# A change to a kernel

A Trainium2 kernel in raw Bass. Each change is traced through the code before it is run; then its result is given, and at the end why.

## The inputs

From the reference program:

~~~python
kernel_name = 'mk_perceiver_d2_seqx_r4_5b85a5'
~~~

The reference program's inputs, by name, type and shape:

~~~text
x: float32 [64, 64, 256]
ctx_1024: float32 [64, 256, 256]
mask_BxS2_ik0: int32 [64, 256]
L0_xattn_Wq: float32 [256, 256]
L0_xattn_bq: float32 [256]
L0_xattn_Wk: float32 [256, 256]
L0_xattn_bk: float32 [256]
L0_xattn_Wv: float32 [256, 256]
L0_xattn_bv: float32 [256]
L0_xattn_Wo: float32 [256, 256]
L0_xattn_bo: float32 [256]
L0_attn_context: float32 [2, 512, 192]
L0_attn_Wq: float32 [256, 1024]
L0_attn_Wk: float32 [192, 1024]
L0_attn_Wv: float32 [192, 1024]
L0_attn_Wout: float32 [1024, 256]
L0_attn_bout: float32 [256]
L0_ffn_ew: float32 [6, 3]
L0_ffn_act_w: float32 [6]
L0_ffn_We: float32 [20, 256, 256]
L0_ffn_be: float32 [20, 256]
L0_ffn_Wq: float32 [6, 256, 256]
L0_ffn_Wk: float32 [6, 256, 256]
L0_ffn_Wv: float32 [6, 256, 256]
L0_ffn_Wo: float32 [6, 256, 256]
L0_ffn_ln_g: float32 [256]
L0_ffn_ln_b: float32 [256]
L1_attn_A: float32 [16]
L1_attn_W_b: float32 [16, 256]
L1_attn_b_b: float32 [16]
L1_attn_W_c: float32 [256, 16]
L1_attn_b_c: float32 [256]
L1_attn_D: float32 [256]
L1_attn_W_t: float32 [1, 256]
L1_attn_b_t: float32 [1]
L1_attn_W_o: float32 [256, 256]
L1_attn_b_o: float32 [256]
L1_ffn_W_fc: float32 [1024, 256]
L1_ffn_b_fc: float32 [1024]
L1_ffn_A_fc: float32 [16, 256]
L1_ffn_B_fc: float32 [1024, 16]
L1_ffn_W_proj: float32 [256, 1024]
L1_ffn_b_proj: float32 [256]
L1_ffn_A_proj: float32 [16, 1024]
L1_ffn_B_proj: float32 [256, 16]
~~~

## The kernel

This version passes the check below. Parts that the changes do not touch are left out, as marked.

~~~python
from contextlib import ExitStack
import concourse.bass as bass
from concourse import mybir
F32 = mybir.dt.float32
I32 = mybir.dt.int32
ALU = mybir.AluOpType
ACT = mybir.ActivationFunctionType
AX = mybir.AxisListType
RMAX = bass.bass_isa.ReduceOp.max
P = 128
B, S, D = 64, 64, 256
TOK = B * S
CTX = 256
DH = D // P
BLK = 512
SUB = BLK // P
NBLK = TOK // BLK
LN_EPS = 1e-5
CELL_EPS = 1e-6
def rows(start, size):
    return bass.ds(start, size)
# ... lines 22 to 25 left out
    def sb(self, name, shape, dt=F32):
        return self.ctx.enter_context(self.nc.sbuf_tensor(f"{self.stage}_{name}", shape, dt))
    def ps(self, name, shape):
        return self.ctx.enter_context(self.nc.psum_tensor(f"{self.stage}_{name}", shape, F32))
    def sem(self, name):
        self.sems.append(self.nc.alloc_semaphore(f"{self.stage}_{name}"))
        return self.sems[-1]
# ... lines 33 to 52 left out
    def __init__(self, mem, const, bank_pair, name="", eps="eps"):
        self.ident, self.mhalf, self.eps = const["ident"], const["mhalf"], const[eps]
# ... lines 55 to 66 left out
        self.turned = mem.sem(name + "turned")
# ... lines 68 to 103 left out
def pairs(eng, step, peel=True):
# ... lines 105 to 111 left out
def block_rows(x):
    return x.rearrange("(s p) d -> p s d", p=P)
def stage_masked_attention(nc, mem, const, x_in, ctx_in, mask_in, W_q, b_q, W_k, b_k, W_v, b_v, W_o, b_o, x_out):
    HEADS, DIM = 16, 16
    HALF_HEADS = P // DIM
    PAIRS = HEADS // 2
    KT = CTX // P
    UNITS = TOK // P
    STEPS = PAIRS
    PER_BATCH = STEPS // 2
    ROW, ROWS = 4, 2 * DIM
    GROUPS = 2 * DH
    SCALE = DIM ** -0.5
    SHUT = 1e20 * SCALE
    HI, LO = 0, 1
    PASSES = ((HI, HI), (HI, LO), (LO, HI))
    F32R = mybir.dt.float32r
    ident, mhalf = const["ident"], const["mhalf"]
# ... lines 130 to 152 left out
    xnT = mem.sb("xnT", [P, DH, P])
    w_kv = mem.sb("w_kv", [P, 2, 2, DH, D], F32R)
    ctxT = mem.sb("ctxT", [P, 2, DH, 2 * CTX], F32R)
    qT = mem.sb("qT", [P, 2, DH, 2, S], F32R)
# ... lines 157 to 159 left out
    prob = mem.sb("prob", [P, 2, PAIRS, CTX])
    row_min = mem.sb("row_min", [P, 2, PAIRS])
    ones = mem.sb("ones", [P, ROWS])
    probT = mem.sb("probT", [P, PER_BATCH, 2, KT, P])
    parity = mem.sb("parity", [P, 2])
    o_sb = mem.sb("o", [P, 2, DH, 2, S])
    oT = mem.sb("oT", [P, DH, P])
# ... lines 167 to 170 left out
    w_lo = mem.sem("w_lo")
# ... lines 172 to 186 left out
    q_hi = mem.sem("q_hi")
# ... lines 188 to 196 left out
    exp_done = mem.sem("exp_done")
    turn_ready = mem.sem("turn_ready")
# ... lines 199 to 201 left out
    inv_ready = mem.sem("inv_ready")
# ... lines 203 to 206 left out
    y_ready = mem.sem("y_ready")
    y_stored = [mem.sem(f"y_stored{i}") for i in range(2)]
    block = mem.block()
    W_LOADS = 8
    Q, K, V, O = range(4)
# ... lines 212 to 325 left out
    def _(pe):
# ... lines 327 to 396 left out
        def turn_probs(u, t):
            g = u * STEPS + t
            b, s = t // PER_BATCH, t % PER_BATCH
            pe.wait_ge(exp_done, g + 1)
            if t > 0 or positive(u):
                pe.wait_ge(turn_copied, g)
            for i in range(2):
                for kt in range(KT):
                    mm = pe.transpose(turn[:, (i * KT + kt) * P:(i * KT + kt + 1) * P], prob[:, b, s * 2 + i, kt * P:(kt + 1) * P], ident[:, :])
            mm.then_inc(turn_ready, 1)
        def attend(u, k, j):
# ... lines 408 to 413 left out
            for what in (VALUE, SUM):
                at = (what * DH + hf) * P
# ... lines 416 to 478 left out
    def _(act):
# ... lines 480 to 495 left out
        def copy_q(v_):
# ... lines 497 to 499 left out
            for oh in range(DH):
                ins = act.activation(qT[:, HI, oh].rearrange("p b q -> p (b q)"), ring[1][:, oh * P:(oh + 1) * P], ACT.Identity, bias=bias[:, Q, oh:oh + 1])
# ... lines 502 to 508 left out
        def exp(u, t):
            b, s = t // PER_BATCH, t % PER_BATCH
            act.wait_ge(min_found, u * STEPS + t + 1)
            for i in range(2):
                p = s * 2 + i
                ins = act.activation(prob[:, b, p, :], prob[:, b, p, :], ACT.Exp, bias=row_min[:, b, p:p + 1], scale=-1.0)
            ins.then_inc(exp_done, 1)
# ... lines 516 to 520 left out
        def store(u, k):
            act.wait_ge(y_ready, u + 1)
            act.dma_start(x_out[rows(u * P, P), :], x_res[:, k, :]).then_inc(y_stored[k], 16)
# ... lines 524 to 572 left out
    def _(dve):
# ... lines 574 to 581 left out
        def find_min(u, k, t):
            g = u * STEPS + t
            b, s = t // PER_BATCH, t % PER_BATCH
            if s == 0:
                if b == 0:
                    dve.wait_ge(shut_ready, u + 1)
                if positive(u):
                    dve.wait_ge(turn_ready, (u - 1) * STEPS + (b + 1) * PER_BATCH)
                dve.wait_ge(score_ready, u * 2 + b + 1)
                dve.memset(score_cell[:, :], 0.0)
            for i in range(2):
                p = s * 2 + i
                ins = dve.tensor_tensor_reduce(prob[:, b, p, :], score[p % ROW][:, p // ROW * CTX:(p // ROW + 1) * CTX],
                                               shut[:, k, b].rearrange("p t r -> p (t r)"), 1.0, 3.4e38, ALU.add, ALU.min,
                                               row_min[:, b, p:p + 1])
            ins.then_inc(min_found, 1)
        def copy_turned(u, t):
            dve.wait_ge(turn_ready, u * STEPS + t + 1)
            if t >= PER_BATCH or positive(u):
                dve.wait_ge(heads_ready, u * GROUPS + t // 2 - 1)
            dve.tensor_copy(probT[:, t % PER_BATCH].rearrange("p i k q -> p (i k q)"), turn[:, :]).then_inc(turn_copied, 1)
        def low(dst, src, hi):
            return dve.tensor_tensor(dst, src, hi.bitcast(F32), ALU.subtract)
        def low_biased(dst, src, b, hi):
            return dve.scalar_tensor_tensor(dst, src, b, hi.bitcast(F32), ALU.add, ALU.subtract)
        def q_lo(v_):
            dve.wait_ge(q_hi, v_ + 1)
            for oh in range(DH):
                lo, hi = (qT[:, part, oh].rearrange("p b q -> p (b q)") for part in (LO, HI))
                ins = low_biased(lo, ring[1][:, oh * P:(oh + 1) * P], bias[:, Q, oh:oh + 1], hi)
            ins.then_inc(q_copied, 1)
        def k_lo(v_, k, oh):
            dve.wait_ge(k_hi, v_ * DH + oh + 1)
            low_biased(kT[:, k, LO, oh, :], ring[oh][:, :], bias[:, K, oh:oh + 1], kT[:, k, HI, oh, :]).then_inc(k_copied, 1)
        def ctx_lo(v_, h):
            dve.wait_ge(ctx_hi, v_ * DH + h + 1)
            low(ctxT[:, LO, h, :], ring[h][:, :], ctxT[:, HI, h, :]).then_inc(in_copied, 1)
        def pick(u, b):
# ... lines 620 to 623 left out
            for what in (VALUE, SUM):
                ins = dve.tensor_scalar(o_sb[:, what, :, b, :], src[:, what, :, 0, :], parity[:, 0:1], None, ALU.mult)
            ins.then_inc(o_picked, 1)
            dve.wait_ge(o_picked, u * 4 + b * 2 + 1)
            for what in (VALUE, SUM):
                ins = dve.scalar_tensor_tensor(o_sb[:, what, :, b, :], src[:, what, :, 1, :], parity[:, 1:2], o_sb[:, what, :, b, :],
                                               ALU.mult, ALU.add)
            ins.then_inc(o_picked, 1)
        def invert(u):
            dve.wait_ge(o_picked, (u + 1) * 4)
            sums = o_sb[:, SUM].rearrange("p h b q -> p (h b q)")
            dve.reciprocal(sums, sums).then_inc(inv_ready, 1)
        def finish(u, k):
            dve.wait_ge(bias_added, u + 1)
            dve.wait_ge(y_mm, u + 2)
            dve.tensor_tensor(x_res[:, k, :], ring[0][:, 0:D], x_res[:, k, :], ALU.add).then_inc(y_ready, 1)
# ... lines 640 to 668 left out
        dve.tensor_reduce(parity[:, :], head_mask[:, :].rearrange("p (r o) -> p o r", o=2), AX.X, ALU.add).then_inc(prep_step, 1)
# ... lines 670 to 672 left out
        low(w_kv[:, :, LO].rearrange(merge), wT[:, K:V + 1].rearrange(merge), w_kv[:, :, HI].rearrange(merge)).then_inc(w_lo, 1)
        for h in range(DH):
            ctx_lo(0, h)
        dve.tensor_copy(oT[:, :, :], bias[:, V, :].unsqueeze(2).to_broadcast([P, DH, P])).then_inc(prep_step, 1)
        q_lo(0)
        dve.wait_ge(y_mm, 1)
        dve.tensor_tensor(out_bias[:, :], heads[:, 0:D], out_bias[:, :], ALU.add).then_inc(prep_step, 1)
# ... lines 680 to 689 left out
def stage_wide_attention(nc, mem, const, x_in, context, W_q, W_k, W_v, W_out, b_out, x_out):
    CD = context.shape[2]
    KEYS = context.shape[0] * context.shape[1]
    HEADS, DIM = W_q.shape[1] // P, P
    KB = KEYS // P
    CP, CT = CD // 2, 2
    SHARP = 1.5 * DIM ** -0.5
    HALF = BLK // 2
    UNITS = HEADS * NBLK
    POOL_BIASES = NBLK - SUB
    FIRST_QUERY, FIRST_SCORES = 2, (4, 5)
    W_LOADS = 4 * 16
    KV = 4
# ... lines 703 to 712 stand in the diff
    cT = mem.sb("cT", [CP, CT, KEYS])
    out_bias = mem.sb("out_bias", [P, D])
    w_qo = mem.sb("w_qo", [P, 2, 2 * D])
# ... lines 716 to 730 stand in the diff
    mean_var = mem.sb("mean_var", [P, NBLK * SUB, 2])
    var_eps = mem.sb("var_eps", [P, NBLK * SUB])
    neg_mean = mem.sb("neg_mean", [P, NBLK * SUB])
    rstd = mem.sb("rstd", [P, NBLK * SUB])
    shift = mem.sb("shift", [P, NBLK * SUB])
    c_loaded = mem.sem("c_loaded")
# ... lines 737 to 751 left out
    w_lo = mem.sem("w_lo")
    kv_ready = mem.sem("kv_ready")
    kv_hi = mem.sem("kv_hi")
    kv_lo = mem.sem("kv_lo")
    q_ready = mem.sem("q_ready")
    q_hi = mem.sem("q_hi")
    q_lo = mem.sem("q_lo")
    score_ready = mem.sem("score_ready")
    max_found = mem.sem("max_found")
# ... lines 761 to 770 stand in the diff
    y_ready = mem.sem("y_ready")
# ... lines 772 to 782 stand in the diff
        unit(0, 0, 0, 0, "first")
        with eng.Fori(0, HEADS // 2 - 1) as pair:
            head(pair, 0, False)
            head(pair, 1, False)
        head(HEADS // 2 - 1, 0, False)
        head(HEADS // 2 - 1, 1, True)
    def head_and_unit(pair, par, n):
        h = pair * 2 + par
        return h, h * NBLK + n
    def kv_dst(par, i, part):
        if i < 2:
            return kT[:, par, part, i * 512:(i + 1) * 512]
# ... lines 795 to 804 stand in the diff
            col = rows((pair * 2 + par) * DIM, DIM)
            for at, w in ((0, W_k), (1, W_v)):
                sp.dma_start(w_kv[:, par, at, :, :], w[:, col].rearrange("(t p) i -> p t i", p=CP)).then_inc(w_loaded[par], 16)
            sp.dma_start(w_qo[:, par, 0:D].rearrange("p (t i) -> p t i", i=DIM),
                         W_q[:, col].rearrange("(t p) i -> p t i", p=P)).then_inc(w_loaded[par], 16)
            sp.dma_start(w_qo[:, par, D:2 * D], W_out[col, :]).then_inc(w_loaded[par], 16)
        sp.dma_start(c_sb, context.rearrange("b m c -> (b m) c").rearrange("(t p) c -> p t c", p=P)).then_inc(c_loaded, 16)
        for n in range(NBLK):
            if (n + 1) * SUB > NBLK * SUB - KB:
                sp.wait_ge(c_turned, CT * (KEYS // 512))
            sp.dma_start(x_all[:, n * SUB:(n + 1) * SUB, :], block_rows(x_in[n * BLK:(n + 1) * BLK, :])).then_inc(x_loaded[n], 16)
# ... lines 816 to 829 stand in the diff
        def rstd_of(n):
            at = slice(n * SUB, (n + 1) * SUB)
            pool.wait_ge(var_ready, n + 1)
            pool.tensor_scalar(neg_mean[:, at], mean_var[:, at, 0], -1.0, None, ALU.mult).then_inc(var_step, 1)
            pool.tensor_tensor(var_eps[:, at], mean_var[:, at, 1], const["eps"][:, 0:SUB], ALU.add).then_inc(var_step, 1)
            pool.wait_ge(var_step, n * 3 + 2)
            pool.tensor_tensor(rstd[:, at], var_eps[:, at], const["mhalf"][:, 0:SUB], ALU.pow).then_inc(var_step, 1)
            pool.wait_ge(var_step, n * 3 + 3)
            pool.tensor_tensor(shift[:, at], neg_mean[:, at], rstd[:, at], ALU.mult).then_inc(shift_ready, 1)
        def add_bias(n):
# ... lines 840 to 860 stand in the diff
            if i < 2:
                for c in range(CT):
                    mm = pe.matmul(bank, w_kv[:, par, 0, c, :], cT[:, c, i * 512:(i + 1) * 512], start=(c == 0), stop=(c == CT - 1))
            else:
                for k in range(KB // 2):
                    kb = (i - 2) * (KB // 2) + k
                    for c in range(CT):
                        mm = pe.matmul(bank[:, k * DIM:(k + 1) * DIM], cT[:, c, kb * P:(kb + 1) * P], w_kv[:, par, 1, c, :],
                                       start=(c == 0), stop=(c == CT - 1))
            mm.then_inc(kv_ready, 1)
# ... lines 871 to 877 stand in the diff
            for half in range(KEYS // 512):
                for i, (a, b) in enumerate(PASSES):
# ... lines 880 to 903 stand in the diff
        def project_out(half, hf, par):
            pe.wait_ge(o_lo, half + 1)
            for s in range(2):
                for i, (a, b) in enumerate(PASSES):
                    mm = pe.matmul(misc_ps[:, s * D:(s + 1) * D], oT[:, hf, a, s * P:(s + 1) * P], w_qo_split[:, par, b, D:2 * D],
                                   start=(i == 0), stop=(i == 2))
            mm.then_inc(y_ready, 1)
        def unit(pair, par, n, u_par, edge):
            h, u = head_and_unit(pair, par, n)
            g = u * SUB
# ... lines 914 to 924 stand in the diff
                    if s == 2:
                        pe.wait_ge(q_lo, u + 2)
# ... lines 927 to 946 stand in the diff
                        pe.wait_ge(w_lo, h + 2)
                    query(behind, 0 if edge == "close" else n + 1)
        pe.wait_ge(c_loaded, 16)
        for c in range(CT):
            for i in range(KEYS // 512):
                for t in range(4):
                    mm = pe.transpose(score[0:CP, c, (i * 4 + t) * P:(i * 4 + t + 1) * P], c_sb[:, i * 4 + t, c * CP:(c + 1) * CP],
                                      ident[:, :])
                mm.then_inc(c_turned, 1)
        pe.wait_ge(c_copied, CT * (KEYS // 512))
        pe.wait_ge(w_loaded[0], W_LOADS)
        for i in range(KV):
            kv(0, i, first_bank(i))
        for n in range(NBLK):
            pe.wait_ge(xn_ready, n + 1)
            for t in range(DH):
                if n:
                    pe.wait_ge(xn_lo, (n - 1) * DH + t + 1)
# ... lines 965 to 983 stand in the diff
            project_out(half, hf, 1)
    @block.scalar
    def _(act):
        def weights_hi(head, par):
# ... lines 988 to 1024 stand in the diff
            act.activation(cT[:, c, at:at + 512], score[0:CP, c, at:at + 512], ACT.Copy).then_inc(c_copied, 1)
        def normalise(n):
            act.wait_ge(shift_ready, n + 1)
            if n >= 2:
                act.wait_ge(xn_turned, (n - 1) * DH)
            for s in range(SUB):
                at = n * SUB + s
                ins = act.activation(xn[:, n % 2, s, :], x_all[:, at, :], ACT.Identity, bias=shift[:, at:at + 1], scale=rstd[:, at:at + 1])
            ins.then_inc(xn_ready, 1)
# ... lines 1034 to 1051 stand in the diff
    @block.vector
    def _(dve):
        def low(dst, src, hi):
            return dve.tensor_tensor(dst, src, hi.bitcast(F32), ALU.subtract)
        def weights_lo(count, par):
            dve.wait_ge(w_hi, count)
# ... lines 1058 to 1105 stand in the diff
                        dve.wait_ge(xn_ready, NBLK)
                    x = x_all[:, (POOL_BIASES + s) * SUB:(POOL_BIASES + s + 1) * SUB, :]
                    dve.tensor_tensor(x, x, out_bias[:, :].unsqueeze(1).to_broadcast([P, SUB, D]), ALU.add).then_inc(bias_added, 1)
            if edge == "first":
                dve.wait_ge(bias_added, NBLK)
        def turned_lo(n):
            for t in range(DH):
                dve.wait_ge(xn_hi, n * DH + t + 1)
                block = slice(n * BLK, (n + 1) * BLK)
                low(xnT[:, LO, t, block], turn_ps[t][:, :], xnT[:, HI, t, block]).then_inc(xn_lo, 1)
        def stats_of(n):
            dve.wait_ge(x_loaded[n], 16)
            for s in range(n * SUB, (n + 1) * SUB):
                ins = dve.bn_stats(stats[:, s, :], x_all[:, s, :])
            ins.then_inc(stats_ready, 1)
            dve.wait_ge(stats_ready, n + 1)
# ... lines 1122 to 1146 stand in the diff
    EDGES = W_e.shape[0]
    ROW = HEADS // DH
    GROUPS = SUB * DH
    SCALE = DIM ** -0.5
    ITER = NBLK // 2
    ident = const["ident"]
    edge, source = [], []
    first_edge = 0
    for c in range(NODES):
        n_src = min(c + 1, PREV)
        edge.append((first_edge + n_src - 1, first_edge, first_edge + n_src // 2))
# ... lines 1158 to 1162 left out
    HI, LO = 0, 1
    PASSES = ((HI, HI), (HI, LO), (LO, HI))
    F32R = mybir.dt.float32r
    MAT = DH * D
# ... lines 1167 to 1189 left out
    qT = mem.sb("qT", [P, DH, BLK])
    kT = mem.sb("kT", [P, DH, BLK])
    v = mem.sb("v", [P, 2, SUB, 2, P])
    prob = mem.sb("prob", [P, 2, ROW, BLK])
    row_max = mem.sb("row_max", [P, ROW, GROUPS])
    row_sum = mem.sb("row_sum", [P, ROW, GROUPS])
    inv_sum = mem.sb("inv_sum", [P, ROW, GROUPS])
    probT = mem.sb("probT", [P, ROW, BLK])
    oT = mem.sb("oT", [P, 2, DH, BLK], F32R)
# ... lines 1199 to 1232 left out
    exp_done = mem.sem("exp_done")
    summed = mem.sem("summed")
    inv_ready = mem.sem("inv_ready")
    prob_ready = mem.sem("prob_ready")
    res_ready = mem.sem("res_ready")
    z_step = mem.sem("z_step")
    y_ready = mem.sem("y_ready")
    y_stored = [mem.sem(f"y_stored{i}") for i in range(2)]
# ... lines 1241 to 1248 left out
    def raw_w(c, m):
        buf, at = (raw_places[0], m) if c % 2 == 0 else (raw_places[1 + m // 4], m % 4)
# ... lines 1251 to 1257 left out
    def half(h):
# ... lines 1259 to 1263 left out
    def raw_here(eng, c):
        eng.wait_ge(raw_loaded[c % 2], 16 * RAW * (c // 2 + 1))
# ... lines 1266 to 1269 left out
    PROJ_ROUND = (2 * NODES - 2) * PROJ_SLOT + 2 * PROJ_LAST
# ... lines 1271 to 1333 left out
    def _(pe):
# ... lines 1335 to 1339 left out
        for c in range(NODES):
            raw_here(pe, c)
            for f in range(3):
# ... lines 1343 to 1350 left out
                for oh in range(DH):
                    at = n * DH + oh
# ... lines 1353 to 1402 left out
        def scores(use, proj):
# ... lines 1404 to 1415 left out
        def turn_probs(use, a, r, X):
            pe.wait_ge(prob_ready, a * ROW + r + 1)
            dst = ring_bank(use + T_AT + r, T_AT + r)
            for s in range(SUB):
                mm = pe.transpose(dst[:, s * P:(s + 1) * P], prob[:, X, r, s * P:(s + 1) * P], ident[:, :])
            mm.then_inc(ring_ready, 1)
# ... lines 1422 to 1445 left out
        def add_output(a):
            for ih in range(DH):
                pe.wait_ge(attended_lo, a * DH + ih + 1)
                for oh in range(DH):
                    for j, (a_, b_) in enumerate(PASSES):
                        mm = pe.matmul(acc[oh][:, :], weight(a_, OUT_AT, ih, half(oh)), oT[:, b_, ih, :], start=False,
                                       stop=(ih == DH - 1 and j == 2))
                    if ih == DH - 1:
                        mm.then_inc(acc_ready, 1)
# ... lines 1455 to 1561 left out
        def exp(a, r, X):
            act.wait_ge(subtracted, a * ROW + r + 1)
            act.activation(prob[:, X, r, :], prob[:, X, r, :], ACT.Exp, scale=SCALE).then_inc(exp_done, 1)
# ... lines 1565 to 1578 left out
        def store(i, X):
            act.wait_ge(y_ready, i * 2 + X + 1)
            act.dma_start(block_rows(x_out[rows((i * 2 + X) * BLK, BLK), :]), x_res[:, X]).then_inc(y_stored[X], 16)
# ... lines 1582 to 1641 left out
    def _(dve):
# ... lines 1643 to 1648 left out
        def low(dst, src, hi, bias=None):
            if bias is None:
                return dve.tensor_tensor(dst, src, hi.bitcast(F32), ALU.subtract)
            return dve.scalar_tensor_tensor(dst, src, bias, hi.bitcast(F32), ALU.add, ALU.subtract)
# ... lines 1653 to 1731 left out
        def body(i, last):
            for c, X in slots():
# ... lines 1734 to 1764 left out
                if c in (3, 4) and X == 0 and not last:
                    Y = c - 3
# ... lines 1767 to 1771 left out
def stage_context_attention(nc, mem, const, x_in, ctx_in, x_out):
    PAIR = 2 * S
    UNITS = TOK // PAIR
    NBUF = 8
    KT = CTX // P
    ident, mhalf = const["ident"], const["mhalf"]
# ... lines 1778 to 1785 left out
    xnT = mem.sb("xnT", [P, 2, DH, P])
    ctxT = mem.sb("ctxT", [P, 2, DH, 2 * CTX])
    row_max = mem.sb("row_max", [P, 2])
    neg_max = mem.sb("neg_max", [P, 2])
    prob = mem.sb("prob", [P, 2, CTX])
    row_sum = mem.sb("row_sum", [P, 2])
    inv_sum = mem.sb("inv_sum", [P, 2])
    probT = mem.sb("probT", [P, 2, KT, P])
# ... lines 1794 to 1805 left out
    turned = mem.sem("turned")
# ... lines 1807 to 1810 left out
    max_ready = mem.sem("max_ready")
    exp_done = mem.sem("exp_done")
# ... lines 1813 to 1815 left out
    inv_ready = mem.sem("inv_ready")
    y_ready = mem.sem("y_ready")
    y_stored = [mem.sem(f"y_stored{i}") for i in range(2)]
# ... lines 1819 to 1841 left out
        def store(u, k):
            pool.wait_ge(var_ready, u + 1)
            pool.tensor_tensor(var_eps[:, k % 2, :], mean_var[:, k, 1:2], const["eps"][:, 0:1], ALU.add).then_inc(eps_added, 1)
            pool.wait_ge(eps_added, u + 1)
            pool.tensor_tensor(rstd[:, k, :], var_eps[:, k % 2, :], mhalf[:, 0:1], ALU.pow).then_inc(rstd_ready, 1)
# ... lines 1847 to 1875 left out
        def turn_probs(u, k):
            j = k % 2
            pe.wait_ge(exp_done, u + 1)
            if exists(u, k, -1):
                pe.wait_ge(probT_copied, u)
            for t in range(KT):
                mm = pe.transpose(probT_ps[:, t * P:(t + 1) * P], prob[:, j, t * P:(t + 1) * P], ident[:, :])
            mm.then_inc(probT_ready, 1)
# ... lines 1884 to 1924 left out
        def exp(u, k):
            j = k % 2
            act.wait_ge(max_ready, u + 1)
            if exists(u, k, -2):
                act.wait_ge(probT_ready, u - 1)
                act.wait_ge(inv_ready, u - 1)
            act.activation(prob[:, j, :], score[j][:, 0:CTX], ACT.Exp, bias=neg_max[:, j:j + 1],
                           accum_out=row_sum[:, j:j + 1]).then_inc(exp_done, 1)
# ... lines 1933 to 1940 left out
        def store(u, k):
            act.wait_ge(y_ready, u + 1)
            act.dma_start(x_out[rows(u * PAIR, PAIR), :], y_sb[:, k % 2, :]).then_inc(y_stored[k % 2], 16)
# ... lines 1944 to 1968 left out
        def find_max(u, k):
            j = k % 2
            dve.wait_ge(score_ready, u + 1)
            dve.tensor_reduce(row_max[:, j:j + 1], score[j][:, 0:CTX], AX.X, ALU.max).then_inc(max_found, 1)
            dve.wait_ge(max_found, u + 1)
            if exists(u, k, -2):
                dve.wait_ge(exp_done, u - 1)
            dve.tensor_scalar(neg_max[:, j:j + 1], row_max[:, j:j + 1], -1.0, None, ALU.mult).then_inc(max_ready, 1)
# ... lines 1977 to 2006 left out
    ident = const["ident"]
    bank = [mem.ps(f"bank{i}", [P, 512]) for i in range(8)]
# ... lines 2009 to 2025 left out
    x_all = mem.sb("x_all", [P, NBLK * SUB, D])
    xnT = mem.sb("xnT", [P, 2, DH, BLK])
# ... lines 2028 to 2046 left out
    y_ready = mem.sem("y_ready")
    y_stored = mem.sem("y_stored")
# ... lines 2049 to 2145 left out
        def store(n):
            act.wait_ge(y_ready, (n + 1) * 2)
            act.dma_start(block_rows(x_out[rows(n * BLK, BLK), :]), of_block(n)).then_inc(y_stored, 16)
# ... lines 2149 to 2179 left out
        def stats_of(n):
            if isinstance(n, int) and n < EARLY:
                dve.wait_ge(x_loaded[n], 16)
            else:
                dve.wait_ge(rest_loaded, 16)
            norm.vector_stats(dve, n, of_block(n))
# ... lines 2186 to 2219 left out
def stage_ffn(nc, mem, const, x_in, W_fc, b_fc, A_fc, B_fc, W_proj, b_proj, A_proj, B_proj, x_out):
# ... lines 2221 to 2227 left out
    HI, LO = 0, 1
    PASSES = ((HI, HI), (HI, LO), (LO, HI))
    F32R = mybir.dt.float32r
    ident = const["ident"]
    bank = [mem.ps(f"bank{i}", [P, 512]) for i in range(8)]
# ... lines 2233 to 2245 left out
    scale = mem.sb("scale", [P, 2])
    inv_scale = mem.sb("inv_scale", [P, 2])
    x_all = mem.sb("x_all", [P, NBLK * SUB, D])
    w_split = {"fc": mem.sb("ws_fc", [P, 2, DH, F], F32R), "proj": mem.sb("ws_proj", [P, 2, FT, D], F32R)}
    xnT = mem.sb("xnT", [P, 2, DH, BLK], F32R)
# ... lines 2251 to 2266 left out
    w_lo = mem.sem("w_lo")
# ... lines 2268 to 2272 left out
    y_ready = mem.sem("y_ready")
    y_stored = mem.sem("y_stored")
# ... lines 2275 to 2303 left out
    TURNS = list(turns())
# ... lines 2305 to 2431 left out
        def store(n, j, first, last):
            act.wait_ge(y_ready, (n + 1) * 2)
            act.dma_start(block_rows(x_out[rows(n * BLK, BLK), :]), of_block(n)).then_inc(y_stored, 16)
# ... lines 2435 to 2457 left out
        def find_max(m):
            dve.wait_ge(w_loaded[NAMES[m]], 16)
            dve.tensor_reduce(amax[:, m:m + 1], flat(w[NAMES[m]]), AX.X, ALU.max, apply_absolute_value=True).then_inc(max_found, 1)
# ... lines 2461 to 2483 left out
        def low(dst, src, hi):
            return dve.tensor_tensor(dst, src, hi.bitcast(F32), ALU.subtract)
# ... lines 2486 to 2540 left out
        mem = Memory(nc, outer, "const")
        const = {"ident": mem.sb("ident", [P, P])} | {n: mem.sb(n, [P, 8]) for n in ("mhalf", "eps", "eps_cell")}
# ... lines 2543 to 2560 left out
~~~

## The check

Each version is built for the chip and then run in the instruction-level simulator with its race detector on. The run must end, and the outputs must be finite and agree with the reference within bounds. A version can fail by a data race, a semaphore race, a deadlock, NaN or inf, wrong values, a read of memory that it has not written, or a refusal by the build. The simulator fills memory that was never written with NaN and refuses most reads of bytes that still belong to an earlier tile. The race detector takes semaphore waits and drains, with what follows from them, as order. Queue order serves between TensorE's matmuls and transposes, except in the row-tile case below; on another engine it does not order a compute instruction's write after an earlier compute instruction's read, whatever the distance. It also counts as data races, when nothing orders them, two engines on one PSUM bank and 32-partition quadrant, reads included; two matmuls from different row tiles of one tiling mode into one bank and quadrant; and two Pool instructions in which different Q7 cores both read or both write the same 16 partitions, the cores being counted from each operand's start partition. A wait on an engine's compute instruction covers its earlier compute instructions. Most reads of SBUF or PSUM bytes last written under another tensor's name are refused, padding included.

## Change 1, to the kernel above

~~~diff
--- before.py
+++ after.py
@@ -703,10 +703,14 @@
     HI, LO = 0, 1
     PASSES = ((HI, HI), (HI, LO), (LO, HI))
     F32R = mybir.dt.float32r
+    F16 = mybir.dt.float16
+    LIFT = 15 * 0.6931471805599453
+    V_TOP = 2.0 ** 14
     ident = const["ident"]
     score = mem.ps("score", [P, 2, KEYS])
     turn_ps = [mem.ps(f"turn{i}", [P, 512]) for i in range(2)]
     pv_ps = mem.ps("pv", [P, 2, HALF])
+    kv_ps, query_ps = turn_ps
     misc_ps = mem.ps("misc", [P, 512])
     x_all = mem.sb("x_all", [P, NBLK * SUB, D])
     xnT = mem.sb("xnT", [P, 2, DH, TOK], F32R)
@@ -716,15 +720,22 @@
     w_qo_split = mem.sb("w_qo_split", [P, 2, 2, 2 * D], F32R)
     w_kv = mem.sb("w_kv", [CP, 2, 2, CT, DIM])
     kT = mem.sb("kT", [P, 2, 2, KEYS], F32R)
-    v = mem.sb("v", [P, 2, 2, KB, DIM], F32R)
+    v = mem.sb("v", [P, 2, 2, KB, DIM], F16)
     qT = mem.sb("qT", [P, 2, 2, BLK], F32R)
     row_max = mem.sb("row_max", [P, 2])
     neg_max = mem.sb("neg_max", [P, 2])
-    row_sum = mem.sb("row_sum", [P, 2])
-    inv_sum = mem.sb("inv_sum", [P, 2])
+    row_sum = mem.sb("row_sum", [P, 2, SUB])
+    inv_sum = mem.sb("inv_sum", [P, 2, SUB])
     prob = mem.sb("prob", [P, 2, KEYS])
-    probT = mem.sb("probT", [P, 2, 2, KB, HALF], F32R)
+    parts = mem.sb("parts", [P, 2, 2 * KEYS], F16)
+    probT = mem.sb("probT", [P, 2, 2, 2, 2 * KB, P], F16)
+    top = mem.sb("top", [P, 2])
+    all_top = mem.sb("all_top", [P, 2])
+    bound = mem.sb("bound", [P, 1])
+    v_down = mem.sb("v_down", [P, 1])
+    v_up = mem.sb("v_up", [P, 1])
     oT = mem.sb("oT", [P, 2, 2, HALF], F32R)
+    w_v_all = prob[0:CP]
     c_sb = x_all[:, NBLK * SUB - KB:NBLK * SUB, 0:CD]
     xn = prob[:, :, :].rearrange("p x (s d) -> p x s d", d=D)
     stats = mem.sb("stats", [P, NBLK * SUB, 6])
@@ -761,10 +772,14 @@
     max_ready = mem.sem("max_ready")
     exp_done = mem.sem("exp_done")
     inv_ready = mem.sem("inv_ready")
-    prob_ready = mem.sem("prob_ready")
-    turn_ready = mem.sem("turn_ready")
-    turn_hi = mem.sem("turn_hi")
-    turn_lo = mem.sem("turn_lo")
+    part_hi = mem.sem("part_hi")
+    part_lo = mem.sem("part_lo")
+    turned = [mem.sem(f"turned{s}") for s in range(SUB)]
+    w_v_loaded = mem.sem("w_v_loaded")
+    top_set = mem.sem("top_set")
+    top_found = mem.sem("top_found")
+    top_shared = mem.sem("top_shared")
+    v_scaled = mem.sem("v_scaled")
     pv_ready = mem.sem("pv_ready")
     o_hi = mem.sem("o_hi")
     o_lo = mem.sem("o_lo")
@@ -772,11 +787,15 @@
     y_added = mem.sem("y_added")
     y_stored = mem.sem("y_stored")
     block = mem.block()
-    def walk(eng, unit):
+    def walk(eng, unit, last_head_unrolled=False):
         def head(pair, par, last):
-            with eng.Fori(0, NBLK // 2 - 1) as i:
-                for j in (1, 2):
-                    unit(pair, par, i * 2 + j, j % 2, "mid")
+            if last and last_head_unrolled:
+                for n in range(1, NBLK - 1):
+                    unit(pair, par, n, n % 2, "mid")
+            else:
+                with eng.Fori(0, NBLK // 2 - 1) as i:
+                    for j in (1, 2):
+                        unit(pair, par, i * 2 + j, j % 2, "mid")
             unit(pair, par, NBLK - 1, 1, "last" if last else "close")
             if not last:
                 unit(pair + par, 1 - par, 0, 0, "open")
@@ -795,10 +814,6 @@
         return v[:, par, part, (i - 2) * (KB // 2):(i - 1) * (KB // 2), :].rearrange("p k d -> p (k d)")
     def first_bank(i):
         return score[:, i // 2, i % 2 * 512:(i % 2 + 1) * 512]
-    def turned_dst(s, bank, part):
-        return probT[:, s // 2, part, bank * (KB // 2):(bank + 1) * (KB // 2), s % 2 * P:(s % 2 + 1) * P]
-    def turned_src(bank):
-        return turn_ps[bank][:, :].rearrange("p (k q) -> p k q", q=P)
     @block.sync
     def _(sp):
         def weights(pair, par):
@@ -816,14 +831,33 @@
             if n == 0:
                 weights(0, 0)
                 sp.dma_start(out_bias[:, :], b_out.partition_broadcast(P)).then_inc(bias_loaded, 16)
+            if n == 1:
+                sp.dma_start(w_v_all, W_v.rearrange("(t p) i -> p t i", p=CP)).then_inc(w_v_loaded, 16)
         weights(0, 1)
-        with sp.Fori(1, HEADS // 2) as pair:
-            for par in range(2):
-                sp.wait_ge(y_ready, (pair * 2 + par - 1) * (2 * NBLK))
-                weights(pair, par)
-        with sp.Fori(0, NBLK) as n:
+        def turn_probs(u, u_par, s):
+            hf = s // 2
+            sp.wait_ge(part_lo, u * SUB + s + 1)
+            if not isinstance(u, int) or u >= 1:
+                sp.wait_ge(turned[s], u * 16)
+            if not isinstance(u, int) or u >= 1:
+                sp.wait_ge(pv_ready, u * 2 - 1 + hf)
+            sp.dma_start_transpose(out=probT[:, u_par, hf, s % 2], in_=parts[:, s % 2, :]).then_inc(turned[s], 16)
+        def unit(pair, par, n, u_par, edge):
+            h, u = head_and_unit(pair, par, n)
+            for s in range(SUB):
+                turn_probs(u, u_par, s)
+            if edge == "close" and not (isinstance(h, int) and h + 2 >= HEADS):
+                sp.wait_ge(w_lo, h + 1)
+                sp.wait_ge(kv_lo, (h + 1) * KV)
+                weights(pair + 1, par)
+            if isinstance(h, int) and h == HEADS - 1 and isinstance(n, int) and n >= 2:
+                store(n - 2)
+        def store(n):
             sp.wait_ge(y_added, n * 2 + ((HEADS - 1) * NBLK + 1) * 2)
-            sp.dma_start(block_rows(x_out[rows(n * BLK, BLK), :]), x_all[:, rows(n * SUB, SUB), :]).then_inc(y_stored, 16)
+            sp.dma_start(block_rows(x_out[n * BLK:(n + 1) * BLK, :]), x_all[:, n * SUB:(n + 1) * SUB, :]).then_inc(y_stored, 16)
+        walk(sp, unit, last_head_unrolled=True)
+        for n in (NBLK - 2, NBLK - 1):
+            store(n)
         sp.wait_ge(y_stored, 16 * NBLK)
     @block.gpsimd
     def _(pool):
@@ -840,21 +874,26 @@
             pool.wait_ge(xn_ready, n + 1)
             x = x_all[:, n * SUB:(n + 1) * SUB, :]
             pool.tensor_tensor(x, x, out_bias[:, :].unsqueeze(1).to_broadcast([P, SUB, D]), ALU.add).then_inc(bias_added, 1)
-        for n in range(NBLK - 1):
+        for n in range(2):
+            rstd_of(n)
+        for m in range(2):
+            pool.wait_ge(top_found, m + 1)
+            pool.partition_all_reduce(all_top[:, m:m + 1], top[:, m:m + 1], P, RMAX).then_inc(top_shared, 1)
+        for n in range(2, NBLK - 1):
             rstd_of(n)
         pool.wait_ge(bias_loaded, 16)
         add_bias(0)
         rstd_of(NBLK - 1)
         for n in range(1, POOL_BIASES):
             add_bias(n)
-        def scale_probs(g, s):
-            pool.wait_ge(inv_ready, g + 1)
-            pool.tensor_tensor(prob[:, s, :], prob[:, s, :], inv_sum[:, s:s + 1].to_broadcast([P, KEYS]), ALU.mult).then_inc(prob_ready, 1)
-        scale_probs(0, 0)
+        def take_rest(g, s):
+            pool.wait_ge(part_hi, g + 1)
+            pool.tensor_tensor(parts[:, s, KEYS:2 * KEYS], prob[:, s, :], parts[:, s, 0:KEYS], ALU.subtract).then_inc(part_lo, 1)
+        take_rest(0, 0)
         with pool.Fori(0, UNITS * SUB // 2 - 1) as i:
             for s in range(2):
-                scale_probs(i * 2 + s + 1, 1 - s)
-        scale_probs(UNITS * SUB - 1, 1)
+                take_rest(i * 2 + s + 1, 1 - s)
+        take_rest(UNITS * SUB - 1, 1)
     @block.tensor
     def _(pe):
         def kv(par, i, bank):
@@ -871,7 +910,7 @@
         def query(par, n):
             for i, (a, b) in enumerate(PASSES):
                 for t in range(DH):
-                    mm = pe.matmul(misc_ps[:, :], w_qo_split[:, par, a, t * DIM:(t + 1) * DIM], xnT[:, b, t, rows(n * BLK, BLK)],
+                    mm = pe.matmul(query_ps[:, :], w_qo_split[:, par, a, t * DIM:(t + 1) * DIM], xnT[:, b, t, rows(n * BLK, BLK)],
                                    start=(i == 0 and t == 0), stop=(i == 2 and t == DH - 1))
             mm.then_inc(q_ready, 1)
         def scores(g, par, u_par, s):
@@ -880,24 +919,16 @@
                     mm = pe.matmul(score[:, s % 2, half * 512:(half + 1) * 512], qT[:, u_par, a, s * P:(s + 1) * P],
                                    kT[:, par, b, half * 512:(half + 1) * 512], start=(i == 0), stop=(i == 2))
             mm.then_inc(score_ready, 1)
-        def turn_probs(g, s, banks_used):
-            pe.wait_ge(prob_ready, g + 1)
-            for bank in range(2):
-                if banks_used:
-                    pe.wait_ge(turn_lo, g * 2 - 1 + bank)
-                for k in range(KB // 2):
-                    at = bank * (KB // 2) + k
-                    mm = pe.transpose(turn_ps[bank][:, k * P:(k + 1) * P], prob[:, s % 2, at * P:(at + 1) * P], ident[:, :])
-                mm.then_inc(turn_ready, 1)
-        def attend(half, hf, par, part, bank_used):
+        def attend(u, u_par, hf, par, part):
             if part == 0:
-                pe.wait_ge(turn_lo, half * 4 + 4)
-                if bank_used:
-                    pe.wait_ge(o_lo, half)
+                for s in range(2):
+                    pe.wait_ge(turned[hf * 2 + s], u * 16 + 16)
+                if not isinstance(u, int) or u >= 1:
+                    pe.wait_ge(o_lo, u * 2 - 1 + hf)
             for k in range(KB // 2):
                 kb = part * (KB // 2) + k
                 for i, (a, b) in enumerate(PASSES):
-                    mm = pe.matmul(pv_ps[:, hf, :], v[:, par, a, kb, :], probT[:, hf, b, kb, :],
+                    mm = pe.matmul(pv_ps[:, hf, :], v[:, par, a, kb, :], probT[:, u_par, hf, :, b * KB + kb, :],
                                    start=(kb == 0 and i == 0), stop=(kb == KB - 1 and i == 2))
             if part == 1:
                 mm.then_inc(pv_ready, 1)
@@ -914,11 +945,8 @@
             before = 1 - par if edge == "open" else par
             behind = 1 - par if edge == "close" else par
             for s in range(SUB):
-                if edge == "close" and s >= 1:
-                    pe.wait_ge(kv_lo, (h + 1) * KV + s)
-                if edge == "open" and s == 0:
-                    pe.wait_ge(kv_lo, (h + 1) * KV)
-                turn_probs(g + s, s, edge != "first" or s >= 1)
+                if s < 2 or edge != "last":
+                    pe.wait_ge(exp_done, g + s + 1)
                 if s < 2:
                     scores(g + s + 2, par, u_par, s + 2)
                 elif edge != "last":
@@ -927,20 +955,20 @@
                         if edge == "close":
                             pe.wait_ge(kv_lo, (h + 1) * KV + 2)
                     scores(g + s + 2, behind, 1 - u_par, s - 2)
+                if s == 3:
+                    if edge == "open":
+                        pe.wait_ge(kv_lo, (h + 1) * KV)
+                    attend(u, u_par, 0, par, 0)
+                elif edge != "first":
+                    hf, part = (s + 1) // 2, (s + 1) % 2
+                    attend(u - 1, 1 - u_par, hf, before, part)
                 if edge == "close":
                     if s == 0:
                         pe.wait_ge(w_loaded[behind], (pair + par + 1) * W_LOADS)
-                    pe.wait_ge(turn_lo, (g + s) * 2 + 1)
-                    kv(behind, s, turn_ps[0][:, :])
-                if s >= 2:
-                    attend(u * 2, 0, par, s - 2, edge != "first")
-                elif edge != "first":
-                    attend(u * 2 - 1, 1, before, s, True)
+                    pe.wait_ge(kv_lo, (h + 1) * KV + s)
+                    kv(behind, s, kv_ps[:, :])
                 if edge != "first" and s >= 2:
-                    if s == 2 and edge != "last":
-                        pe.wait_ge(q_lo, u + 2)
-                    else:
-                        pe.wait_ge(y_added, u * 2 - 4 + s)
+                    pe.wait_ge(y_added, u * 2 - 4 + s)
                     project_out(u * 2 - 4 + s, s - 2, before)
                 if s == 0 and edge != "last":
                     if edge == "close":
@@ -965,19 +993,16 @@
                 for s in range(SUB):
                     mm = pe.transpose(turn_ps[t][:, s * P:(s + 1) * P], xn[:, n % 2, s, t * P:(t + 1) * P], ident[:, :])
                 mm.then_inc(xn_turned, 1)
-            if n == FIRST_QUERY:
-                pe.wait_ge(w_lo, 1)
-                query(0, 0)
-            if n in FIRST_SCORES:
-                if n == FIRST_SCORES[0]:
-                    pe.wait_ge(kv_lo, KV)
-                    pe.wait_ge(q_lo, 1)
-                s = FIRST_SCORES.index(n)
-                scores(s, 0, 0, s)
         pe.wait_ge(xn_lo, NBLK * DH)
+        pe.wait_ge(w_lo, 1)
+        query(0, 0)
+        pe.wait_ge(kv_lo, KV)
+        pe.wait_ge(q_lo, 1)
+        for s in range(2):
+            scores(s, 0, 0, s)
         walk(pe, unit)
-        for part in range(2):
-            attend(UNITS * 2 - 1, 1, 1, part, True)
+        for hf, part in ((0, 1), (1, 0), (1, 1)):
+            attend(UNITS - 1, 1, hf, 1, part)
         for hf in range(2):
             half = UNITS * 2 - 2 + hf
             pe.wait_ge(y_added, half)
@@ -988,37 +1013,50 @@
             act.activation(w_qo_split[:, par, HI, :], w_qo[:, par, :], ACT.Copy).then_inc(w_hi, 1)
         def kv_hi_part(par, i, bank, count):
             act.wait_ge(kv_ready, count)
-            act.activation(kv_dst(par, i, HI), bank, ACT.Copy).then_inc(kv_hi, 1)
+            if i < 2:
+                act.activation(kv_dst(par, i, HI), bank, ACT.Copy).then_inc(kv_hi, 1)
+            else:
+                act.activation(kv_dst(par, i, HI), bank, ACT.Copy, scale=v_down[:, :]).then_inc(kv_hi, 1)
         def query_hi(u, u_par):
             act.wait_ge(q_ready, u + 1)
-            act.activation(qT[:, u_par, HI, :], misc_ps[:, :], ACT.Copy).then_inc(q_hi, 1)
+            act.activation(qT[:, u_par, HI, :], query_ps[:, :], ACT.Copy).then_inc(q_hi, 1)
         def output_hi(half, hf):
-            act.wait_ge(pv_ready, half + 1)
-            act.activation(oT[:, hf, HI, :], pv_ps[:, hf, :], ACT.Copy).then_inc(o_hi, 1)
-        def exp(g, s):
+            act.wait_ge(pv_ready, half + 3)
+            act.activation(oT[:, hf, HI, :], pv_ps[:, hf, :], ACT.Copy, scale=v_up[:, :]).then_inc(o_hi, 1)
+        def exp(u, u_par, s):
+            g = u * SUB + s
             act.wait_ge(max_ready, g + 1)
+            if not isinstance(g, int) or g >= 2:
+                act.wait_ge(part_lo, g - 1)
             act.activation(prob[:, s % 2, :], score[:, s % 2, :], ACT.Exp, bias=neg_max[:, s % 2:s % 2 + 1], scale=SHARP,
-                           accum_out=row_sum[:, s % 2:s % 2 + 1]).then_inc(exp_done, 1)
+                           accum_out=row_sum[:, u_par, s:s + 1]).then_inc(exp_done, 1)
+        def take_leading(u, s):
+            g = u * SUB + s
+            act.wait_ge(exp_done, g + 1)
+            if s >= 2:
+                act.wait_ge(turned[s - 2], u * 16 + 16)
+            elif not isinstance(u, int) or u >= 1:
+                act.wait_ge(turned[s + 2], u * 16)
+            act.activation(parts[:, s % 2, 0:KEYS], prob[:, s % 2, :], ACT.Copy).then_inc(part_hi, 1)
         def unit(pair, par, n, u_par, edge):
             h, u = head_and_unit(pair, par, n)
             g = u * SUB
             for s in range(SUB):
-                if s + 1 < SUB or edge != "last":
-                    exp(g + s + 1, (s + 1) % 2)
+                if s + 1 < SUB:
+                    exp(u, u_par, s + 1)
+                    take_leading(u, s + 1)
+                elif edge != "last":
+                    exp(u + 1, 1 - u_par, 0)
+                    take_leading(u + 1, 0)
                 if s == 0 and edge == "close":
                     act.wait_ge(w_loaded[1 - par], (pair + par + 1) * W_LOADS)
                     weights_hi(h + 1, 1 - par)
-                if edge != "first" and s % 2 == 0:
+                if edge != "first" and s % 2 == 1:
                     output_hi(u * 2 - 2 + s // 2, s // 2)
-                for bank in range(2):
-                    act.wait_ge(turn_ready, (g + s) * 2 + bank + 1)
-                    if bank == 0 and s % 2 == 0 and edge != "first":
-                        act.wait_ge(pv_ready, u * 2 - 1 + s // 2)
-                    act.activation(turned_dst(s, bank, HI), turned_src(bank), ACT.Copy).then_inc(turn_hi, 1)
                 if s == 1 and edge != "last":
                     query_hi(u + 1, 1 - u_par)
                 if edge == "close":
-                    kv_hi_part(1 - par, s, turn_ps[0][:, :], (h + 1) * KV + s + 1)
+                    kv_hi_part(1 - par, s, kv_ps[:, :], (h + 1) * KV + s + 1)
         for i in range(CT * (KEYS // 512)):
             act.wait_ge(c_turned, i + 1)
             c, at = i // 2, i % 2 * 512
@@ -1034,18 +1072,22 @@
         act.wait_ge(w_loaded[0], W_LOADS)
         weights_hi(0, 0)
         normalise(0)
-        for i in range(KV):
+        for i in range(2):
             kv_hi_part(0, i, first_bank(i), i + 1)
         normalise(1)
         for n in range(NBLK):
+            if n == 2:
+                act.wait_ge(v_scaled, 3)
+                for i in range(2, KV):
+                    kv_hi_part(0, i, first_bank(i), i + 1)
             for t in range(DH):
                 act.wait_ge(xn_turned, n * DH + t + 1)
                 act.activation(xnT[:, HI, t, n * BLK:(n + 1) * BLK], turn_ps[t][:, :], ACT.Copy).then_inc(xn_hi, 1)
             if n + 2 < NBLK:
                 normalise(n + 2)
-            if n == FIRST_QUERY:
-                query_hi(0, 0)
-        exp(0, 0)
+        query_hi(0, 0)
+        exp(0, 0, 0)
+        take_leading(0, 0)
         walk(act, unit)
         for hf in range(2):
             output_hi(UNITS * 2 - 2 + hf, hf)
@@ -1058,48 +1100,55 @@
             low(w_qo_split[:, par, LO, :], w_qo[:, par, :], w_qo_split[:, par, HI, :]).then_inc(w_lo, 1)
         def kv_lo_part(par, i, bank, count):
             dve.wait_ge(kv_hi, count)
-            low(kv_dst(par, i, LO), bank, kv_dst(par, i, HI)).then_inc(kv_lo, 1)
+            if i < 2:
+                low(kv_dst(par, i, LO), bank, kv_dst(par, i, HI)).then_inc(kv_lo, 1)
+            else:
+                dve.scalar_tensor_tensor(kv_dst(par, i, LO), bank, v_down[:, :], kv_dst(par, i, HI), ALU.mult, ALU.subtract).then_inc(kv_lo, 1)
         def query_lo(u, u_par):
             dve.wait_ge(q_hi, u + 1)
-            low(qT[:, u_par, LO, :], misc_ps[:, :], qT[:, u_par, HI, :]).then_inc(q_lo, 1)
+            low(qT[:, u_par, LO, :], query_ps[:, :], qT[:, u_par, HI, :]).then_inc(q_lo, 1)
         def output_lo(half, hf):
             dve.wait_ge(o_hi, half + 1)
-            low(oT[:, hf, LO, :], pv_ps[:, hf, :], oT[:, hf, HI, :]).then_inc(o_lo, 1)
-        def add_output(half, hf, n):
-            x = x_all[:, rows(n * SUB + hf * 2, 2), :].rearrange("p s d -> p (s d)")
+            dve.scalar_tensor_tensor(oT[:, hf, LO, :], pv_ps[:, hf, :], v_up[:, :], oT[:, hf, HI, :].bitcast(F32), ALU.mult, ALU.subtract)\
+                .then_inc(o_lo, 1)
+        def add_output(half, hf, n, u_par):
             dve.wait_ge(y_ready, half + 1)
-            dve.tensor_tensor(x, misc_ps[:, :], x, ALU.add).then_inc(y_added, 1)
+            for s in range(hf * 2, hf * 2 + 2):
+                x = x_all[:, rows(n * SUB + s, 1), :].rearrange("p s d -> p (s d)")
+                ins = dve.scalar_tensor_tensor(x, misc_ps[:, s % 2 * D:(s % 2 + 1) * D], inv_sum[:, u_par, s:s + 1], x, ALU.mult, ALU.add)
+            ins.then_inc(y_added, 1)
         def find_max(g, s):
             one = slice(s % 2, s % 2 + 1)
             dve.wait_ge(score_ready, g + 1)
             dve.tensor_reduce(row_max[:, one], score[:, s % 2, :], AX.X, ALU.max).then_inc(max_found, 1)
             dve.wait_ge(max_found, g + 1)
-            dve.tensor_scalar(neg_max[:, one], row_max[:, one], -SHARP, None, ALU.mult).then_inc(max_ready, 1)
-        def invert_sum(g, s):
-            dve.wait_ge(exp_done, g + 1)
-            dve.reciprocal(inv_sum[:, s:s + 1], row_sum[:, s:s + 1]).then_inc(inv_ready, 1)
+            dve.tensor_scalar(neg_max[:, one], row_max[:, one], -SHARP, LIFT, ALU.mult, ALU.add).then_inc(max_ready, 1)
+        def invert_sum(u, u_par, s):
+            dve.wait_ge(exp_done, u * SUB + s + 1)
+            dve.reciprocal(inv_sum[:, u_par, s:s + 1], row_sum[:, u_par, s:s + 1]).then_inc(inv_ready, 1)
         def unit(pair, par, n, u_par, edge):
             h, u = head_and_unit(pair, par, n)
             g = u * SUB
             block_before = NBLK - 1 if edge == "open" else n - 1
             for s in range(SUB):
-                if s + 1 < SUB or edge != "last":
-                    invert_sum(g + s + 1, (s + 1) % 2)
+                if s < 2 or edge != "last":
+                    find_max(g + s + 2, s)
+                if edge != "first" and s == 3:
+                    add_output(u * 2 - 2, 0, block_before, 1 - u_par)
+                if s + 1 < SUB:
+                    invert_sum(u, u_par, s + 1)
+                elif edge != "last":
+                    invert_sum(u + 1, 1 - u_par, 0)
                 if s == 0 and edge == "close":
                     weights_lo(h + 2, 1 - par)
-                if edge != "first" and s % 2 == 0:
+                if edge != "first" and s % 2 == 1:
                     output_lo(u * 2 - 2 + s // 2, s // 2)
-                for bank in range(2):
-                    dve.wait_ge(turn_hi, (g + s) * 2 + bank + 1)
-                    low(turned_dst(s, bank, LO), turned_src(bank), turned_dst(s, bank, HI)).then_inc(turn_lo, 1)
-                    if bank == 0 and (s < 2 or edge != "last"):
-                        find_max(g + s + 2, s)
                 if s == 1 and edge != "last":
                     query_lo(u + 1, 1 - u_par)
                 if edge == "close":
-                    kv_lo_part(1 - par, s, turn_ps[0][:, :], (h + 1) * KV + s + 1)
-                if edge != "first" and s >= 2:
-                    add_output(u * 2 - 4 + s, s - 2, block_before)
+                    kv_lo_part(1 - par, s, kv_ps[:, :], (h + 1) * KV + s + 1)
+                if edge != "first" and s == 3:
+                    add_output(u * 2 - 1, 1, block_before, 1 - u_par)
                 if edge == "first":
                     if s == 0:
                         dve.wait_ge(bias_loaded, 16)
@@ -1122,25 +1171,45 @@
             for s in range(n * SUB, (n + 1) * SUB):
                 ins = dve.bn_aggr(mean_var[:, s, :], stats[:, s, :])
             ins.then_inc(var_ready, 1)
+        def find_top(m, of):
+            dve.tensor_reduce(top[0:of.shape[0], m:m + 1], of, AX.XY, ALU.max, apply_absolute_value=True).then_inc(top_found, 1)
+        def scale_values():
+            dve.wait_ge(top_shared, 2)
+            dve.tensor_tensor(bound[:, :], all_top[:, 0:1], all_top[:, 1:2], ALU.mult).then_inc(v_scaled, 1)
+            dve.wait_ge(v_scaled, 1)
+            dve.tensor_scalar(v_up[:, :], bound[:, :], CD / V_TOP, 1e-30, ALU.mult, ALU.max).then_inc(v_scaled, 1)
+            dve.wait_ge(v_scaled, 2)
+            dve.reciprocal(v_down[:, :], v_up[:, :]).then_inc(v_scaled, 1)
+        dve.memset(top[:, :], 0.0).then_inc(top_set, 1)
+        dve.memset(bound[:, :], 0.0).then_inc(pv_ready, 2)
+        dve.wait_ge(c_loaded, 16)
+        dve.wait_ge(top_set, 1)
+        find_top(0, c_sb)
         stats_of(0)
         weights_lo(1, 0)
-        for i in range(KV):
+        for i in range(2):
             kv_lo_part(0, i, first_bank(i), i + 1)
-            if i >= 1:
-                stats_of(i)
+        stats_of(1)
+        dve.wait_ge(w_v_loaded, 16)
+        find_top(1, w_v_all)
+        stats_of(2)
+        scale_values()
+        stats_of(3)
         for n in range(NBLK):
+            if n == 2:
+                for i in range(2, KV):
+                    kv_lo_part(0, i, first_bank(i), i + 1)
             turned_lo(n)
             if n + KV < NBLK:
                 stats_of(n + KV)
-            if n == FIRST_QUERY:
-                query_lo(0, 0)
-            if n in FIRST_SCORES:
-                find_max(FIRST_SCORES.index(n), FIRST_SCORES.index(n))
-        invert_sum(0, 0)
+        query_lo(0, 0)
+        for s in range(2):
+            find_max(s, s)
+        invert_sum(0, 0, 0)
         walk(dve, unit)
         for hf in range(2):
             output_lo(UNITS * 2 - 2 + hf, hf)
-            add_output(UNITS * 2 - 2 + hf, hf, NBLK - 1)
+            add_output(UNITS * 2 - 2 + hf, hf, NBLK - 1, 1)
 def stage_cell(nc, mem, const, x_in, ew, act_w, W_e, b_e, W_q, W_k, W_v, W_o, ln_g, ln_b, x_out):
     NODES, PREV, HEADS = W_q.shape[0], 5, 8
     DIM = D // HEADS
~~~

### Trace

1. The diff, in order.
- Setup: `F16`, `LIFT`, `V_TOP`; `kv_ps, query_ps = turn_ps`.
- SBUF: `v` to F16, new `parts`, reshaped `probT`, wider `row_sum`/`inv_sum`, new `top`, `all_top`, `bound`, `v_down`, `v_up`; `w_v_all = prob[0:CP]`.
- Semaphores: `part_hi/lo`, `turned[s]`, `w_v_loaded`, `top_*`, `v_scaled` replace the turn semaphores.
- `walk` gains an unrolled last head.
- SP: loads W_v at n == 1, issues DMA transposes, weights and stores.
- Pool: two all-reduces after two `rstd_of`, then `take_rest`.
- PE: queries into `turn_ps[1]`, transposes removed, attend delayed.
- ACT: scaled V and output, `take_leading`, V parts delayed to n == 2.
- DVE: `find_top`, `scale_values`, scaled residual add, `LIFT` in the maximum.

2. Space. TOK = 4096, NBLK = 8, SUB = 4. KEYS = `context.shape[0] * context.shape[1]` = 2 * 512 = 1024, so KB = 8. Eight-head sizes do not enter. In KiB: x_all 32, xnT 64, cT 8, out_bias 1, w_qo 4, w_qo_split 8, w_kv 4, kT 16, v 8, qT 8, prob 8, parts 8, probT 32, oT 4. That is 205 KiB = 209920 B. Stats 768, mean_var 256, four 128-byte tensors 512, small ones about 108, const 608: about 212172 B. The Trainium skill's SBUF page gives about 208 KiB usable, 212992 B. `v` loses 8 KiB and `parts` adds 8 KiB, so net growth is under 100 B before padding. It fits on the printed tensors, with a thin margin.

3. Operand legality. The transpose reads `parts[:, s % 2, :]`, fp16 [128, 2048], and writes [128, 16, 128] in SBUF from SP. The DMA page of the Trainium skill asks for a 2-byte dtype, HWDGE, SBUF destination and partitions in multiples of 16; all hold. All transposes come from one queue. Attend multiplies fp16 by fp16 into 256 fp32 columns, half a bank. Pool touches only SBUF. V's low part reads PSUM once and fp16 SBUF once. No refusal appears.

4. Steady transposes. For u = 0, s = 2: ACT waits `turned[0]` 16 before overwriting parts slot 0. For u = 1, s = 0 it waits `turned[2]` 16. SP waits `part_lo`, whose Pool producer waited `part_hi`, so both halves of `parts` are written. `exp` at g waits `part_lo` g-1, the count after g-2 is read. Slots hold.

5. probT reuse. DVE adds 2 to `pv_ready` at the start, so half h finishes at h+3. SP at u = 2, hf = 0 waits 3, which is half 0 of unit 0. At u = 1 it waits 1 and 2, met by the memset. At u, hf it waits 2u-1+hf = (2(u-2)+hf)+3. `output_hi(half)` waits half+3. Counts agree.

6. Score and sums. PE waits `exp_done` g+s+1 before rewriting that score slot, and DVE's maximum preceded that exp through `max_ready`. `row_sum[:, u_par]` and `inv_sum[:, 1 - u_par]` alternate by unit; `add_output` waits `y_ready`, which follows `o_lo`, a later DVE increment than the reciprocals. These close.

7. Startup deadlock? ACT at n == 2 waits `v_scaled` 3. DVE reaches `scale_values` before its turned loop; it needs `top_shared` 2, which needs Pool past `rstd_of(1)` (`var_ready` 2 from `stats_of(1)`) and `top_found` 2. DVE's `kv_lo_part(0, 0..1)` needs only ACT's first two parts. No cycle.

8. New alias: who else writes `prob` at startup? `w_v_all = prob[0:CP]` covers both prob slots on CP partitions. `xn = prob[:, :, :].rearrange(...)` is the same storage: `xn[:, 0]` is prob slot 0 and `xn[:, 1]` slot 1. SP issues the W_v load at n == 1 with no wait before it. DVE waits `w_v_loaded` 16 and reads all of `w_v_all` in `find_top(1, w_v_all)`. Does anything hold ACT's normalise until that read is over?

9. `normalise(0)` waits only `act.wait_ge(shift_ready, n + 1)`, value 1. `shift_ready` 1 comes from Pool's `rstd_of(0)`, which waits `var_ready` 1. DVE raises that in `stats_of(0)`, which stands before `wait_ge(w_v_loaded, 16)` and `find_top(1, ...)`. Pool runs `for n in range(2): rstd_of(n)` before its first `top_found` wait. ACT's earlier waits are on `c_turned` and `w_loaded[0]`; W_v signals neither.

10. So `xn[:, 0]`, partitions 0 to CP-1, is written by ACT with no order against the W_v DMA write. `normalise(1)` likewise needs only `shift_ready` 2, from `stats_of(1)`, also before `find_top(1)`. In fact PE needs xn 0 for `xn_turned` while a late W_v load may overwrite it. No wait connects them in either direction. The suspicion stands as a data race on every schedule.

11. Second alias: `find_top(0, c_sb)`. c_sb is x_all rows 24 to 31. SP waits `c_turned` 4 before loading blocks 6 and 7 there. `c_turned` is raised by PE transposes, which do not depend on DVE's `find_top(0)`; PE waits only `c_loaded`. SP never waits `top_found`. The DVE read of c_sb and the DMA write of x_all rows 24 to 27 are therefore also unordered, although the DVE read likely ends first.

12. Remaining: `top` is memset, then `wait_ge(top_set, 1)`, and the all-reduce waits `top_found`, so all 128 partitions are written. `v_up` and `v_down` are read by ACT after `v_scaled` 3, and DVE's own `kv_lo_part` follows `kv_hi`. The last head's unrolled stores cover n-2 = 0..5 and then 6 and 7, eight in all, matching 16 * NBLK.

13. Ranking. The build and the waits look sound. The first fault met is W_v's load sharing `prob` with `normalise(0)` and `normalise(1)`, unordered on every schedule; the c_sb read against the x load is the second. A race detector that goes by waits should report a data race early in this stage, before wrong values could be compared.

Verdict before the run: it fails with a data race (chance of passing: 4 in 100).

### Result

The version failed with a data race.

~~~text
RaceCondition: Single-core race (core 0)
WRITE(wide_x_all) without proper synchronization with prior op READ(wide_x_all) which is DVE instruction #1767, but this WRITE is only synchronized with DVE instructions through #1764. The current op is SDMA packets on HWDGE queue of SP (qSPDynamicHW) engines 0,1,2,3,4,5,6,7,8,9,10,11,12,13,14,15 (#149 on engine 0).
Prior Instruction I-7282 : DVE TensorReduce wait:S[wide_top_set]>=1 out=[dt.float32@wide_top_set:[[2, 128], [1, 1]]] in=[dt.float32@wide_x_all_set+6144:[[8192, 128], [256, 8], [1, 192]]] op=AluOpType.max axis=AxisListType.XY apply_absolute_value=True  update:S[wide_top_found]++1
Current Instruction I-2932 :  SP DMACopy wait:S[wide_c_turned]>=4 out=[dt.float32@wide_x_all_set+6144:[[8192, 128], [256, 4], [1, 256]]] in=[dt.float32@x_after_1_set+786432:[[256, 128], [32768, 4], [1, 256]]] queue=qSPDynamicHW mode=Copy oob_is_err=True cce_op=AluOpType.bypass single_packet=False ant_dge_precooked=True  update:S[wide_x_loaded6]+=16
~~~

## Trying a fix

Step 11: DVE #1767 is `find_top(0, c_sb)`; SP's `x_loaded6` write waits only `c_turned` 4. Steps 8 to 10 give the `prob` alias. Similar reuse gaps: `pv_ps` is one bank but `attend` waits `o_lo` one short; `invert_sum` overwrites `inv_sum` just read by `add_output`.

~~~diff
--- before.py
+++ after.py
@@ -736,5 +736,5 @@
     v_up = mem.sb("v_up", [P, 1])
     oT = mem.sb("oT", [P, 2, 2, HALF], F32R)
-    w_v_all = prob[0:CP]
+    w_v_all = x_all[0:CP, NBLK * SUB - KB:NBLK * SUB, :].rearrange("p (t s) d -> p t (s d)", t=CT)
     c_sb = x_all[:, NBLK * SUB - KB:NBLK * SUB, 0:CD]
     xn = prob[:, :, :].rearrange("p x (s d) -> p x s d", d=D)
@@ -828,10 +828,12 @@
             if (n + 1) * SUB > NBLK * SUB - KB:
                 sp.wait_ge(c_turned, CT * (KEYS // 512))
+            if n * SUB == NBLK * SUB - KB:
+                sp.wait_ge(top_found, 1)
+                sp.dma_start(w_v_all, W_v.rearrange("(t p) i -> p t i", p=CP)).then_inc(w_v_loaded, 16)
+                sp.wait_ge(top_found, 2)
             sp.dma_start(x_all[:, n * SUB:(n + 1) * SUB, :], block_rows(x_in[n * BLK:(n + 1) * BLK, :])).then_inc(x_loaded[n], 16)
             if n == 0:
                 weights(0, 0)
                 sp.dma_start(out_bias[:, :], b_out.partition_broadcast(P)).then_inc(bias_loaded, 16)
-            if n == 1:
-                sp.dma_start(w_v_all, W_v.rearrange("(t p) i -> p t i", p=CP)).then_inc(w_v_loaded, 16)
         weights(0, 1)
         def turn_probs(u, u_par, s):
@@ -925,5 +927,5 @@
                     pe.wait_ge(turned[hf * 2 + s], u * 16 + 16)
                 if not isinstance(u, int) or u >= 1:
-                    pe.wait_ge(o_lo, u * 2 - 1 + hf)
+                    pe.wait_ge(o_lo, u * 2 + hf)
             for k in range(KB // 2):
                 kb = part * (KB // 2) + k
@@ -1139,4 +1141,6 @@
                     invert_sum(u, u_par, s + 1)
                 elif edge != "last":
+                    if edge != "first":
+                        dve.wait_ge(y_added, u * 2 - 1)
                     invert_sum(u + 1, 1 - u_par, 0)
                 if s == 0 and edge == "close":
~~~

W_v now borrows rows 24 to 31 of `x_all` between `top_found` 1 and 2, before blocks 6 and 7 load; `prob` is left to `xn`. `find_top(1)` needs only blocks 0 and 1, so no cycle appears. The raised `o_lo` count keeps PE out of the bank while the preceding half is read, and `y_added` orders the reciprocal's write. No space is added. A further hidden race or a numeric fault in the fp16 path remains the main risk. Chance of passing: 77 in 100.

The patched version passed the check.

The pass bears out the new order between the DVE read and block 6's load, in the simulator and not on a chip. It cures the fault. The hunks for `prob`, `o_lo` and `y_added` were not run alone, so none is proven needed. Given up: W_v's early load; blocks 6 and 7 now also wait until DVE has read W_v. PE's overlap with the preceding half's read of `pv_ps` was itself a bank collision under the check, so ending it gives up nothing that was allowed. For the reported pair alone, waiting for `top_found` 1 before blocks 6 and 7 would do.

## Why change 1 failed

The deciding rule comes from the check's text: semaphore waits and drains, with what follows from them, count as order. Two engines that start on the same semaphore are not ordered by it. Before the change PE alone read `c_sb`, and its own increments guarded the reuse; the change added a second reader on DVE and left the old wait as it was.

A chip has the same hole. The Trainium skill's architecture page says the engines synchronize only through semaphores. An early load could mix x data into the maximum that `top` holds, giving a wrong fp16 scale for V. The read likely finishes first; not run.

The trace in hindsight. The forecast was right, but the verdict put another cause first: step 13 ranks the reported pair second, calling W_v "The first fault met". `normalise(0)`, the other side of the `prob` pair, must follow `stats_of(0)`, which likely explains the order. That pair is in no message; it stays a code finding.

Step 6 is false: "These close." At u = 1, s = 3, `add_output` reads `inv_sum[:, 0, 0:1]`, then `invert_sum(2, 0, 0)` writes it on DVE with no wait covering the read.

No step tested `pv_ps` as one bank: PE's hf 1 writes are not held behind the ACT and DVE reads of hf 0, nor its hf 0 writes behind the reads of the preceding unit's hf 1. For these waits and the one missing in step 6, step 13's "the waits look sound" is false too.

The patched version closes all of these, but no run reported the last three.

To carry over. When a change adds a reader to a buffer that is later reused under another view, list every wait before the reuse and check that one of them follows the new reader, not only the old ones. On an engine other than TensorE, check same-engine reads before a later write as well, under this checker's rule.
